# A change to a kernel

A Trainium2 kernel in Tile for eight cores. Each change is traced through the code before it is run; then its result is given, and at the end why.

## The inputs

From the reference program:

~~~python
kernel_name = 'mk_adaln_d1_jaxref_r8_d2fa8e'
~~~

The reference program's inputs, by name, type and shape, before any split over the cores:

~~~text
L0_attn_x: bfloat16 [2, 512, 256]
L0_attn_w_qkv: bfloat16 [256, 768]
L0_attn_w_o: bfloat16 [256, 256]
L0_attn_dw1: bfloat16 [256, 1, 4, 128]
L0_attn_qkw: bfloat16 [1, 4, 128, 4, 16]
L0_attn_dd_w: bfloat16 [256, 1, 64]
L0_ffn_router_w: bfloat16 [256, 8]
L0_ffn_gate_w: bfloat16 [8, 256, 256]
L0_ffn_up_w: bfloat16 [8, 256, 256]
L0_ffn_down_w: bfloat16 [8, 256, 256]
L0_ffn_shared_gate_w: bfloat16 [256, 256]
L0_ffn_shared_up_w: bfloat16 [256, 256]
L0_ffn_shared_down_w: bfloat16 [256, 256]
L0_c: bfloat16 [2, 256]
L0_wmod: bfloat16 [256, 1536]
~~~

## The kernel

This version passes the check below.

~~~python
import numpy as np
from concourse import mybir, bass
from concourse.libnrt import PhysicalAddress, get_dma_mask_from_physical, logical_to_physical_core_id
F32 = mybir.dt.float32
F16 = mybir.dt.float16
BF = mybir.dt.bfloat16
U32 = mybir.dt.uint32
ACTF = mybir.ActivationFunctionType
ALU = mybir.AluOpType
AX = mybir.AxisListType
POOL = mybir.EngineType.Pool
NODE = 128
def input_shard_spec():
    return {"L0_attn_x": ("core_a", ("core_b", "hbm"), None), "L0_c": ("core_a", None)}
def peers(arm):
    base = (arm.logical - arm.logical % 8) % NODE
    return arm.logical % 8, [
        logical_to_physical_core_id(base + r, arm.node_id_4, trn_type="TRN2") for r in range(8)
    ]
def send(src_phys, dst_phys, mask, src, dst, sem):
    legal = get_dma_mask_from_physical(src_phys, dst_phys)
    mask &= legal
    pa = PhysicalAddress.from_phys(dst_phys)
    return bass.RemoteDMATransfer(
        dma_engine_mask=mask, srcs=[src], dsts=[bass.Dst(dst, rid=pa.rid, pnc=pa.pnc, write_sem=sem)]
    )
def bc(ap, axis, n):
    u = ap.unsqueeze(axis)
    shape = list(u.shape)
    shape[axis] = n
    return u.to_broadcast(shape)
def kernel(tc, ins, outs):
    nc = tc.nc
    with (
        tc.sbuf_pool(name="sb", bufs=1) as sb,
        tc.sbuf_pool(name="wk", bufs=2) as wk,
        tc.sbuf_pool(name="wk4", bufs=4) as wk4,
        tc.psum_pool(name="ps", bufs=1) as ps,
    ):
        got = [
            sb.tile([128, 4, 768], F16, name="rq"),
            sb.tile([128, 4, 128], F16, name="rA"),
            sb.tile([128, 4, 128], F16, name="rB"),
            sb.tile([128, 4, 256], F16, name="ro"),
            sb.tile([128, 8, 256], BF, name="fin"),
        ]
        zz = sb.tile([128, 512], F16, name="zz")
        ones = sb.tile([128, 128], F32, name="ones")
        nc.gpsimd.memset(ones[:], 1.0)
        nc.vector.memset(got[4][:, 0:5, :], 0.0)
        nc.gpsimd.memset(got[4][:, 5:8, :], 0.0)
        nc.vector.memset(zz[:], 0.0)
        with tc.collective(replica_groups=[list(range(8))], shared_outs=[t[:] for t in got], sems=5) as cc:
            with tc.manual_schedule():
                body(tc, nc, cc, ins, outs, sb, wk, wk4, ps, got, zz, ones)
def body(tc, nc, cc, ins, outs, sb, wk, wk4, ps, got, zz, ones):
    pe, dve, act, pool, sp = nc.tensor, nc.vector, nc.scalar, nc.gpsimd, nc.sync
    rq, rA, rB, ro, fin = got
    x, c = ins["L0_attn_x"], ins["L0_c"]
    psL = lambda: ps.tile([128, 512], F32, tag="L", bufs=3, name="psL")
    psU = lambda: ps.tile([128, 512], F32, tag="U", bufs=2, name="psU")
    psO = lambda: ps.tile([128, 512], F32, tag="O", bufs=2, name="psO")
    psM = lambda: ps.tile([128, 512], F32, tag="M", bufs=1, name="psM")
    xt = sb.tile([128, 256], BF, name="xt")
    cT = sb.tile([128, 2], BF, name="cT")
    wmod = sb.tile([128, 2, 1536], BF, name="wmod")
    dw1 = sb.tile([128, 2, 512], BF, name="dw1")
    wqkv = sb.tile([128, 2, 768], BF, name="wqkv")
    qkw = sb.tile([128, 4, 64], BF, name="qkw")
    ddw = sb.tile([128, 2, 64], BF, name="ddw")
    wo = sb.tile([128, 2, 256], BF, name="wo")
    rw = sb.tile([128, 2, 8], BF, name="rw")
    wmv = ins["L0_wmod"][:, :].rearrange("(k p) f -> p k f", p=128)
    sp.dma_start(out=xt[:], in_=x[0])
    with nc.allow_non_contiguous_dma(reason="tiny"):
        act.dma_start(out=cT[:], in_=c[0].rearrange("(k p) -> p k", p=128))
    sp.dma_start(out=wmod[:, :, 0:512], in_=wmv[:, :, 0:512])
    act.dma_start(out=dw1[:], in_=ins["L0_attn_dw1"][:, :, :, :].rearrange("(k p) g c f -> p k (g c f)", p=128))
    sp.dma_start(out=wqkv[:], in_=ins["L0_attn_w_qkv"][:, :].rearrange("(k p) f -> p k f", p=128))
    with nc.allow_non_contiguous_dma(reason="small rows"):
        sp.dma_start(out=qkw[:], in_=ins["L0_attn_qkw"][0].rearrange("c k i n -> k c (i n)"))
        sp.dma_start(out=ddw[:], in_=ins["L0_attn_dd_w"][:, 0, :].rearrange("(k p) m -> p k m", p=128))
        sp.dma_start(out=rw[:], in_=ins["L0_ffn_router_w"][:, :].rearrange("(k p) f -> p k f", p=128))
    sp.dma_start(out=wo[:], in_=ins["L0_attn_w_o"][:, :].rearrange("(k p) f -> p k f", p=128))
    sp.dma_start(out=wmod[:, :, 512:1536], in_=wmv[:, :, 512:1536])
    def warm(n, cols=512):
        t = psM()
        for _ in range(n):
            pe.matmul(t[:, 0:cols], lhsT=zz[:, 0:128], rhs=zz[:, 0:cols], start=True, stop=True)
    warm(6)
    mhalf = sb.tile([128, 4], F32, name="mhalf")
    id32 = sb.tile([128, 128], F32, name="id32")
    idf = sb.tile([128, 128], F16, name="idf")
    idb = sb.tile([128, 128], BF, name="idb")
    cm = sb.tile([128, 128], BF, name="cm")
    iot = sb.tile([128, 8], F32, name="iot")
    onef = sb.tile([128, 128], F16, name="onef")
    scr = sb.tile([128, 1], F32, name="scr")
    Sel = sb.tile([128, 8, 128], F16, name="Sel")
    pool.memset(mhalf[:], -0.5)
    sel = dict(pattern=[[-1, 128]], base=0, channel_multiplier=1)
    pool.affine_select(out=id32[:], in_=ones[:], compare_op=ALU.is_equal, fill=0.0, **sel)
    act.activation(scr[:], ones[:, 0:1], ACTF.Gelu_apprx_tanh)
    pool.memset(cm[:], 0.0)
    pool.affine_select(out=cm[:], in_=cm[:], compare_op=ALU.is_ge, fill=-1.0e30, **sel)
    pool.iota(iot[:], pattern=[[1, 8]], base=0, channel_multiplier=0, allow_small_or_imprecise_dtypes=True)
    pool.memset(onef[:], 1.0)
    sq = sb.tile([128, 4, 2, 17], F32, name="sq")
    pool.memset(sq[:, :, :, 16:17], 16e-6)
    dve.tensor_copy(idf[:], id32[:])
    dve.tensor_copy(idb[:], id32[:])
    dve.tensor_copy(Sel[:].rearrange("p a (h n) -> p a h n", n=16), bc(idf[:].rearrange("p (a n) -> p a n", n=16), 2, 8))
    def ln_stats(src, nm):
        st = sb.tile([128, 6], F32, name=nm + "st")
        mv = sb.tile([128, 2], F32, name=nm + "mv")
        rs = sb.tile([128, 1], F32, name=nm + "rs")
        dve.bn_stats(st[:], src)
        dve.bn_aggr(mv[:], st[:])
        dve.tensor_scalar(rs[:], mv[:, 1:2], 1e-5, None, ALU.add)
        pool.tensor_tensor(rs[:], rs[:], mhalf[:, 0:1], ALU.pow)
        return mv, rs
    mv1, rs1 = ln_stats(xt[:], "a")
    th = sb.tile([128, 2], F32, name="th")
    ch = sb.tile([128, 2], F32, name="ch")
    s32 = sb.tile([128, 2], F32, name="s32")
    r1 = sb.tile([128, 2], F32, name="r1")
    sp3 = sb.tile([128, 2, 3], BF, name="sp3")
    act.activation(th[:], cT[:], ACTF.Tanh, scale=0.5)
    dve.tensor_scalar(ch[:], cT[:], 0.5, None, ALU.mult)
    dve.scalar_tensor_tensor(s32[:], th[:], 1.0, ch[:], ALU.add, ALU.mult)
    dve.tensor_copy(sp3[:, :, 0], s32[:])
    xn = sb.tile([128, 256], F32, name="xn")
    dve.tensor_sub(sp3[:, :, 1], s32[:], sp3[:, :, 0])
    dve.tensor_scalar(xn[:], xt[:], mv1[:, 0:1], rs1[:], ALU.subtract, ALU.mult)
    dve.tensor_sub(r1[:], s32[:], sp3[:, :, 0])
    dve.tensor_sub(sp3[:, :, 2], r1[:], sp3[:, :, 1])
    modc = sb.tile([128, 12], F32, name="modc")
    pm = psU()
    for blk in range(4):
        for k in range(2):
            pe.matmul(pm[:, blk * 2 : blk * 2 + 2], lhsT=wmod[:, k, blk * 128 : blk * 128 + 128], rhs=sp3[:, k, 0:2],
                      start=k == 0, stop=k == 1)
    ptk = [psL(), psL()]
    for k in range(2):
        pe.transpose(ptk[k][:, 0:128], xn[:, k * 128 : (k + 1) * 128], id32[:])
    dve.tensor_reduce(modc[:, 0:4], pm[:, 0:8].rearrange("p (a b) -> p a b", b=2), AX.X, ALU.add)
    dve.tensor_scalar(modc[:, 2:4], modc[:, 2:4], 1.0, None, ALU.add)
    sa, ca, sb2, cb = modc[:, 0:2], modc[:, 2:4], modc[:, 6:8], modc[:, 8:10]
    hT = sb.tile([128, 2, 128], F16, name="hT")
    act.activation(hT[:, 0, :], ptk[0][:, 0:128], ACTF.Identity, bias=sa[:, 0:1], scale=ca[:, 0:1])
    dve.tensor_scalar(hT[:, 1, :], ptk[1][:, 0:128], ca[:, 1:2], sa[:, 1:2], ALU.mult, ALU.add)
    warm(2)
    wqk = sb.tile([128, 2, 2, 256], BF, name="wqk")
    for a in range(2):
        for k in range(2):
            (pool, dve)[k].tensor_copy(wqk[:, k, a, :].rearrange("p (h n) -> p h n", n=16),
                                       wqkv[:, k, a * 256 : a * 256 + 256].rearrange("p (n h) -> p h n", h=16))
    dwh = sb.tile([128, 4, 128], F16, name="dwh")
    for a in range(2):
        pt = psL()
        for ci in range(2):
            c0 = (2 * a + ci) * 128
            for k in range(2):
                pe.matmul(pt[:, ci * 128 : (ci + 1) * 128], lhsT=dw1[:, k, c0 : c0 + 128], rhs=hT[:, k, :],
                          start=k == 0, stop=k == 1)
        act.activation(dwh[:, 2 * a : 2 * a + 2, :].rearrange("p a t -> p (a t)"), pt[:, 0:256], ACTF.Gelu_apprx_tanh)
    wd = [psU(), psU()]
    pdd = psO()
    for k in range(2):
        pe.matmul(pdd[:, 0:64], lhsT=hT[:, k, :], rhs=ddw[:, k, :], start=k == 0, stop=k == 1)
    pv = psL()
    for k in range(2):
        pe.matmul(pv[:, 0:256], lhsT=hT[:, k, :], rhs=wqkv[:, k, 512:768].rearrange("p (n h) -> p h n", h=16),
                  start=k == 0, stop=k == 1)
    for ci in range(4):
        pe.matmul(wd[ci // 2][:, ci % 2 * 64 : ci % 2 * 64 + 64], lhsT=dwh[:, ci, :], rhs=qkw[:, ci, :],
                  start=True, stop=True)
    pay = sb.tile([128, 768], F16, name="pay")
    pqk = [psL(), psL()]
    for which in range(2):
        for j in range(2):
            for k in range(2):
                pe.matmul(pqk[which][:, j * 128 : (j + 1) * 128], lhsT=wqk[:, k, which, 128 * j : 128 * j + 128],
                          rhs=hT[:, k, :], start=k == 0, stop=k == 1)
    warm(8)
    dd = sb.tile([128, 2, 2, 16], F32, name="dd")
    act.activation(dd[:].rearrange("p a b m -> p (a b m)"), pdd[:, 0:64], ACTF.Tanh)
    act.copy(pay[:, 512:768], pv[:, 0:256])
    act.activation(pay[:, 0:256], pqk[0][:, 0:256], ACTF.Copy, scale=0.25)
    act.copy(pay[:, 256:512], pqk[1][:, 0:256])
    def exchange(i, src, to=(0, 1, 2, 3)):
        for arm in tc.SwitchCoreId([POOL], n=4 * NODE):
            me, phys = peers(arm)
            gg, b = me % 4, me // 4
            cc.remote_dma_fused([
                send(phys[me], phys[b * 4 + j], 0xF << (4 * j), src(j), got[i][:, gg, :], cc.sems[i].sem)
                for j in to
            ])
    W = [w[:, 0:128].rearrange("p (c i n) -> p c i n", i=4, n=16) for w in wd]
    Am = sb.tile([128, 4, 2, 2, 64], F16, name="Am")
    ss = sb.tile([128, 4, 2], F32, name="ss")
    rr = sb.tile([128, 4, 2], F32, name="rr")
    w1 = sb.tile([128, 4, 2, 16], F32, name="w1")
    w2 = sb.tile([128, 4, 2, 16], F32, name="w2")
    pr = [[sb.tile([128, 2, 16, 16], F32, name=f"pr{a}{i}") for i in range(2)] for a in range(2)]
    tt = sb.tile([128, 2, 256], F32, name="tt")
    def rms(a):
        cs = slice(2 * a, 2 * a + 2)
        dve.tensor_copy(w1[:, cs], W[a][:, :, 0:2, :])
        dve.tensor_mul(sq[:, cs, :, 0:16], w1[:, cs], w1[:, cs])
        dve.tensor_reduce(ss[:, cs], sq[:, cs], AX.X, ALU.add)
        for i in (1, 0):
            pool.tensor_tensor(rr[:, cs, i], ss[:, cs, i], mhalf[:, 0:2], ALU.pow)
        dve.tensor_scalar(w2[:, cs], W[a][:, :, 2:4, :], 4.0, None, ALU.mult)
    def outer(a, i):
        cs = slice(2 * a, 2 * a + 2)
        u1, u2 = w1[:, cs, i, :], w2[:, cs, i, :]
        o_, i_ = (u2, u1) if a == 0 else (u1, u2)
        dve.tensor_mul(pr[a][i][:], bc(o_, 3, 16), bc(i_, 2, 16))
    def mix(a):
        for ci in range(2):
            act.activation(tt[:, ci, :], pr[a][1][:, ci].rearrange("p m n -> p (m n)"), ACTF.Copy,
                           scale=rr[:, 2 * a + ci, 1:2])
            dg = tt[:, ci, 0:256:17]
            pool.tensor_add(dg, dg, dd[:, a, ci])
            dve.scalar_tensor_tensor(Am[:, :, a, ci, :], pr[a][0][:, ci].rearrange("p (g m) n -> p g (m n)", g=4),
                                     rr[:, 2 * a + ci, 0:1], tt[:, ci, :].rearrange("p (g f) -> p g f", g=4),
                                     ALU.mult, ALU.add)
    exchange(0, lambda j: pay[:])
    rms(0)
    dve.tensor_scalar(dd[:, :, 0, :], dd[:, :, 0, :], 1.0, None, ALU.add)
    outer(0, 1)
    outer(0, 0)
    mix(0)
    AT = sb.tile([128, 4, 128], F16, name="AT")
    pa = [psL(), psL()]
    for j in range(4):
        pe.matmul(pa[j // 2][:, j % 2 * 128 : j % 2 * 128 + 128], lhsT=Am[:, j, 0].rearrange("p c f -> p (c f)"),
                  rhs=idf[:], start=True, stop=True)
    warm(10)
    act.copy(AT[:, 0:2].rearrange("p j t -> p (j t)"), pa[0][:, 0:256])
    act.activation(scr[:], ones[:, 0:1], ACTF.Exp)
    dve.tensor_copy(AT[:, 2:4].rearrange("p j t -> p (j t)"), pa[1][:, 0:256])
    exchange(1, lambda j: AT[:, j, :])
    rms(1)
    outer(1, 1)
    outer(1, 0)
    mix(1)
    exchange(2, lambda j: Am[:, j, 1].rearrange("p c f -> p (c f)"))
    cc.wait_inc(cc.sems[0], 16, acquire=[rq[:]])
    cc.wait_inc(cc.sems[1], 16, acquire=[rA[:]])
    qT = lambda r, j: rq[:, r, j * 128 : (j + 1) * 128]
    kT = lambda r, j: rq[:, r, 256 + j * 128 : 384 + j * 128]
    kT_ = lambda n, j: rq[:, 0:n, 256 + j * 128 : 384 + j * 128]
    vv = lambda r: rq[:, r, 512:768]
    kx = sb.tile([128, 2, 4, 512], F16, name="kx")
    qx = [sb.tile([128, 2, 4, 128], F16, name=f"qx{r}") for r in range(4)]
    vx = [sb.tile([128, 4, 256], F16, name=f"vx{r}") for r in range(4)]
    op = sb.tile([128, 4, 256], F16, name="op")
    ats = {}
    def selp(r, ci, ps_=psM, on_dve=False):
        pa = ps_()
        for m in range(4):
            pe.matmul(pa[:, m * 128 : (m + 1) * 128], lhsT=Sel[:, ci * 4 + m, :], rhs=rA[:, r, :],
                      start=True, stop=True)
        at = wk4.tile([128, 4, 128], F16, name="at")
        (dve.tensor_copy if on_dve else act.copy)(at[:].rearrange("p m t -> p (m t)"), pa[:])
        ats[r, ci] = at
    def mult(r, ci, eng1=dve):
        src, dst = ((qT, qx[r][:, :, :, :]), (kT, kx[:, :, :, r * 128 : (r + 1) * 128]))[ci]
        for j in range(2):
            (eng1 if j else dve).tensor_mul(dst[:, j], bc(src(r, j), 1, 4), ats[r, ci][:])
    def buildv(r, n, eng):
        eng.tensor_mul(
            vx[r][:, n, :].rearrange("p (h m) -> p h m", m=16),
            vv(r).rearrange("p (h m) -> p h m", m=16), bc(rB[:, r, 64 + n * 16 : 80 + n * 16], 1, 16))
    class Item:
        pass
    plan = [(0, (0, 1), 0), (1, (0, 1), 1), (1, (2, 3), 1)] + [(2, (n,), 2) for n in range(4)]
    plan += [(3, (n,), 3) for n in range(4)] + [(0, (2, 3), 4)]
    part0 = sb.tile([128, 256], F16, name="part0")
    items = []
    for i, (r, hs_, g) in enumerate(plan):
        t = Item()
        t.r, t.hs, t.g, t.na = r, hs_, g, len(hs_)
        t.ext, t.nb, t.w = (r + 1) * 128, r + 1, (r + 1) * 128 * len(hs_)
        t.first = i == 0 or plan[i - 1][2] != g
        t.last = i == len(plan) - 1 or plan[i + 1][2] != g
        items.append(t)
    def logits(t):
        t.pl = psL()
        for a, n in enumerate(t.hs):
            c0 = a * t.ext
            for j in range(2):
                pe.matmul(t.pl[:, c0 : c0 + t.ext], lhsT=qx[t.r][:, j, n, :], rhs=kT_(t.nb, j), start=j == 0, stop=False)
            for j in range(2):
                pe.matmul(t.pl[:, c0 : c0 + t.ext], lhsT=qT(t.r, j), rhs=kx[:, j, n, 0 : t.ext], start=False, stop=False)
            pe.matmul(t.pl[:, c0 + t.r * 128 : c0 + t.ext], lhsT=idb[:], rhs=cm[:], start=False, stop=True)
        t.ng = wk4.tile([128, 2], F32, name="ng")
        t.su = wk4.tile([128, 2], F32, name="su")
        t.P = wk4.tile([128, 512], F16, name="P")
    def rowmax(t):
        dve.tensor_reduce(t.ng[:, 0 : t.na], t.pl[:, 0 : t.w].rearrange("p (a s) -> p a s", a=t.na), AX.X, ALU.max,
                          negate=True)
    def expo(t):
        for a in range(t.na):
            cs = slice(a * t.ext, (a + 1) * t.ext)
            act.activation(t.P[:, cs], t.pl[:, cs], ACTF.Exp, bias=t.ng[:, a : a + 1], scale=1.0,
                           accum_out=t.su[:, a : a + 1])
    def diag(t):
        ri = wk4.tile([128, 2], F32, name="ri")
        dve.reciprocal(ri[:, 0 : t.na], t.su[:, 0 : t.na])
        t.dg = wk4.tile([128, 2, 128], F16, name="dg")
        pool.affine_select(out=t.dg[:, 0 : t.na, :], in_=bc(ri[:, 0 : t.na], 2, 128), compare_op=ALU.is_equal,
                           fill=0.0, pattern=[[0, t.na], [-1, 128]], base=0, channel_multiplier=1)
    def transp(t):
        pp = psM()
        for a in range(t.na):
            for b in range(t.nb):
                bs = slice(a * t.ext + b * 128, a * t.ext + (b + 1) * 128)
                pe.matmul(pp[:, bs], lhsT=t.P[:, bs], rhs=t.dg[:, a, :], start=True, stop=True)
        t.PT = wk4.tile([128, 512], F16, name="PT")
        act.copy(t.PT[:, 0 : t.w], pp[:, 0 : t.w])
    def pv_(t):
        t.pu = psU()
        t.o = psO()[:, 0:256] if t.first else items[items.index(t) - 1].o
        if t.g == 4:
            pe.matmul(t.o, lhsT=idf[:], rhs=part0[:], start=True, stop=False)
        for a, n in enumerate(t.hs):
            for b in range(t.nb):
                bs = slice(a * t.ext + b * 128, a * t.ext + (b + 1) * 128)
                pe.matmul(t.pu[:, a * 256 : a * 256 + 256], lhsT=t.PT[:, bs], rhs=vv(b), start=b == 0, stop=b == t.nb - 1)
                for j in range(2):
                    js = slice(j * 128, (j + 1) * 128)
                    pe.matmul(t.o[:, js], lhsT=vx[b][:, n, js], rhs=t.PT[:, bs],
                              start=t.first and a == 0 and b == 0 and j == 0 and t.g != 4, stop=False)
    def zmul(t):
        t.Z = wk4.tile([128, 2, 256], F16, name="Z")
        n0 = t.hs[0]
        dve.tensor_mul(
            t.Z[:, 0 : t.na, :].rearrange("p a (h m) -> p a h m", m=16),
            t.pu[:, 0 : t.na * 256].rearrange("p (a h m) -> p a h m", a=t.na, m=16),
            bc(rB[:, t.r, n0 * 16 : (n0 + t.na) * 16].rearrange("p (a m) -> p a m", m=16), 2, 16))
        t.zs = [t.Z[:, a, :] for a in range(t.na)]
        if not t.first:
            t.zs = items[items.index(t) - 1].zs + t.zs
        if not t.last and len(t.zs) == 2:
            zs = wk4.tile([128, 256], F16, name="zs")
            dve.tensor_add(zs[:], t.zs[0], t.zs[1])
            t.zs = [zs[:]]
    def zadd(t):
        if not t.last:
            return
        for i, z in enumerate(t.zs):
            for j in range(2):
                js = slice(j * 128, (j + 1) * 128)
                pe.matmul(t.o[:, js], lhsT=z[:, js], rhs=idf[:], start=False, stop=i == len(t.zs) - 1 and j == 1)
        act.copy(part0[:] if t.g == 0 else op[:, t.r, :], t.o)
    gate = sb.tile([128, 2, 2], F32, name="gate")
    gt = sb.tile([128, 2, 2], F32, name="gt")
    wor = sb.tile([128, 2, 256], F16, name="wor")
    woT = sb.tile([128, 2, 256], F16, name="woT")
    gab = sb.tile([128, 256], F32, name="gab")
    rgab = sb.tile([128, 256], F32, name="rgab")
    dgb = sb.tile([128, 2, 128], F16, name="dgb")
    dgr = sb.tile([128, 2, 128], F16, name="dgr")
    rgb = sb.tile([128, 2], F32, name="rgb")
    ga, gb = gate[:, 0, :], gate[:, 1, :]
    def side0():
        pm = psM()
        for blk in range(4, 12):
            for k in range(2):
                pe.matmul(pm[:, blk * 3 : blk * 3 + 3], lhsT=wmod[:, k, blk * 128 : blk * 128 + 128],
                          rhs=sp3[:, k, :], start=k == 0, stop=k == 1)
        dve.tensor_reduce(modc[:, 4:12], pm[:, 12:36].rearrange("p (a b) -> p a b", b=3), AX.X, ALU.add)
        dve.tensor_scalar(modc[:, 8:10], modc[:, 8:10], 1.0, None, ALU.add)
    def side1():
        raw = modc[:].rearrange("p (a b) -> p a b", a=2)[:, :, 4:6]
        pool.tensor_scalar(gt[:], raw, 0.0, 0.5, ALU.is_ge, ALU.mult)
        pool.tensor_scalar(gate[:], raw, 0.25, None, ALU.max)
        pool.tensor_tensor(gt[:], gt[:], gate[:], ALU.add)
        pool.tensor_scalar(gate[:], raw, -0.25, -0.25, ALU.min, ALU.add)
        pool.tensor_tensor(gate[:], gt[:], gate[:], ALU.add)
    def side2():
        dve.reciprocal(rgb[:], gb)
        for k in range(2):
            pool.tensor_scalar(wor[:, k, :].rearrange("p (h n) -> p h n", n=16),
                               wo[:, k, :].rearrange("p (n h) -> p h n", h=16), ga[:, k : k + 1], None, ALU.mult)
            pool.affine_select(out=dgb[:, k, :], in_=gb[:, k : k + 1].to_broadcast([128, 128]),
                               compare_op=ALU.is_equal, fill=0.0, **sel)
            pool.affine_select(out=dgr[:, k, :], in_=rgb[:, k : k + 1].to_broadcast([128, 128]),
                               compare_op=ALU.is_equal, fill=0.0, **sel)
    def side3():
        pw = psL()
        for j in range(2):
            for k in range(2):
                pe.matmul(pw[:, j * 256 + k * 128 : j * 256 + (k + 1) * 128], lhsT=wor[:, k, 128 * j : 128 * j + 128],
                          rhs=idf[:], start=True, stop=True)
        act.copy(woT[:].rearrange("p a b -> p (a b)"), pw[:])
    def side4():
        pg = psL()
        for k in range(2):
            pe.matmul(pg[:, k * 128 : (k + 1) * 128], lhsT=onef[:], rhs=dgb[:, k, :], start=True, stop=True)
        act.copy(gab[:], pg[:, 0:256])
        pr_ = psL()
        for k in range(2):
            pe.matmul(pr_[:, k * 128 : (k + 1) * 128], lhsT=onef[:], rhs=dgr[:, k, :], start=True, stop=True)
        act.copy(rgab[:], pr_[:, 0:256])
    def front(t):
        logits(t)
        rowmax(t)
        expo(t)
    vq = [(0, 0), (0, 1), (1, 0), (1, 1), (1, 2), (1, 3), (0, 2), (0, 3)] + [(r, n) for r in (2, 3) for n in range(4)]
    def vchunk(k):
        for _ in range(k):
            if vq:
                r, n = vq.pop(0)
                buildv(r, n, pool)
    I = items
    N = len(items)
    selp(0, 0, psL)
    selp(0, 1, on_dve=True)
    selp(1, 0, psL)
    selp(1, 1, psL)
    mult(0, 0)
    mult(0, 1, pool)
    logits(I[0])
    mult(1, 0)
    mult(1, 1, pool)
    cc.wait_inc(cc.sems[2], 16, acquire=[rB[:]])
    rowmax(I[0])
    expo(I[0])
    logits(I[1])
    selp(2, 0, psU)
    selp(2, 1, psO)
    vchunk(2)
    diag(I[0])
    rowmax(I[1])
    transp(I[0])
    mult(2, 0)
    expo(I[1])
    logits(I[2])
    mult(2, 1)
    vchunk(2)
    pv_(I[0])
    rowmax(I[2])
    diag(I[1])
    expo(I[2])
    logits(I[3])
    transp(I[1])
    zmul(I[0])
    rowmax(I[3])
    vchunk(2)
    diag(I[2])
    expo(I[3])
    extra = {
        1: [lambda: selp(3, 0)],
        2: [lambda: mult(3, 0), lambda: selp(3, 1)],
        3: [lambda: mult(3, 1)],
        4: [side0],
        5: [side1],
        6: [side2],
        9: [side3],
        10: [side4],
    }
    wgu = sb.tile([128, 9, 2, 2, 256], BF, name="wgu")
    wdn = sb.tile([128, 9, 2, 256], BF, name="wdn")
    pool.tensor_copy(wgu[0:1, :, :, :, 0], rA[0:1, 0, 0:36].rearrange("p (a b c) -> p a b c", a=9, b=2))
    pool.tensor_copy(wdn[0:1, :, :, 0], rA[0:1, 0, 0:18].rearrange("p (a b) -> p a b", a=9))
    for j, nm in enumerate(("gate", "up")):
        for k in range(2):
            sp.dma_start(
                out=wgu[:, 0:8, k, j, :],
                in_=ins[f"L0_ffn_{nm}_w"][:, k * 128 : (k + 1) * 128, :].rearrange("e p f -> p e f"),
            )
        sp.dma_start(
            out=wgu[:, 8, :, j, :], in_=ins[f"L0_ffn_shared_{nm}_w"][:, :].rearrange("(k p) f -> p k f", p=128)
        )
    for k in range(2):
        sp.dma_start(
            out=wdn[:, 0:8, k, :],
            in_=ins["L0_ffn_down_w"][:, k * 128 : (k + 1) * 128, :].rearrange("e p f -> p e f"),
        )
    sp.dma_start(out=wdn[:, 8, :, :], in_=ins["L0_ffn_shared_down_w"][:, :].rearrange("(k p) f -> p k f", p=128))
    for i in range(1, N):
        t = I[i]
        if i + 2 < N:
            diag(I[i + 2])
        vchunk(2)
        if i >= 2:
            zmul(I[i - 1])
        if i + 3 < N:
            logits(I[i + 3])
            rowmax(I[i + 3])
        if i + 1 < N:
            transp(I[i + 1])
        if i + 3 < N:
            expo(I[i + 3])
        pv_(t)
        zadd(I[i - 1])
        for f in extra.get(i, []):
            f()
    exchange(3, lambda j: op[:, j, :], (1, 2, 3))
    zmul(items[-1])
    zadd(items[-1])
    exchange(3, lambda j: op[:, j, :], (0,))
    cc.wait_inc(cc.sems[3], 16, acquire=[ro[:]])
    py = psU()
    pe.matmul(py[:, 0:256], lhsT=idb[:], rhs=xt[:], start=True, stop=False)
    warm(4)
    for s_ in range(4):
        for j in range(2):
            pe.matmul(py[:, 0:256], lhsT=ro[:, s_, j * 128 : (j + 1) * 128], rhs=woT[:, j, :], start=False,
                      stop=s_ == 3 and j == 1)
    warm(2)
    x2 = sb.tile([128, 256], F32, name="x2")
    x2g = sb.tile([128, 256], F16, name="x2g")
    xn2 = sb.tile([128, 256], F16, name="xn2")
    mv2, rs2 = ln_stats(py[:, 0:256], "b")
    act.copy(x2[:], py[:, 0:256])
    dve.tensor_scalar(xn2[:], x2[:], mv2[:, 0:1], rs2[:], ALU.subtract, ALU.mult)
    h2T = sb.tile([128, 2, 128], F16, name="h2T")
    ptk = [psL(), psL()]
    for k in range(2):
        pe.matmul(ptk[k][:, 0:128], lhsT=xn2[:, k * 128 : (k + 1) * 128], rhs=idf[:], start=True, stop=True)
    act.activation(h2T[:, 0, :], ptk[0][:, 0:128], ACTF.Identity, bias=sb2[:, 0:1], scale=cb[:, 0:1])
    dve.tensor_scalar(h2T[:, 1, :], ptk[1][:, 0:128], cb[:, 1:2], sb2[:, 1:2], ALU.mult, ALU.add)
    warm(1)
    plg = psL()
    for k in range(2):
        pe.matmul(plg[:, 0:8], lhsT=h2T[:, k, :], rhs=rw[:, k, :], start=k == 0, stop=k == 1)
    psh = psO()
    for k in range(2):
        pe.matmul(psh[:], lhsT=h2T[:, k, :], rhs=wgu[:, 8, k].rearrange("p a b -> p (a b)"), start=k == 0, stop=k == 1)
    warm(1)
    lg = sb.tile([128, 8], F32, name="lg")
    mx = sb.tile([128, 8], F32, name="mx")
    ix = sb.tile([128, 8], U32, name="ix")
    ixf = sb.tile([128, 1], F32, name="ixf")
    oh = sb.tile([128, 8], F16, name="oh")
    sc = sb.tile([128, 1], F32, name="sc")
    hs = sb.tile([128, 2], F32, name="hs")
    dve.tensor_copy(lg[:], plg[:, 0:8])
    dve.max(mx[:], lg[:])
    act.activation(sc[:], mx[:, 0:1], ACTF.Tanh, scale=0.5)
    dve.max_index(ix[:], mx[:], lg[:])
    dve.tensor_copy(ixf[:], ix[:, 0:1])
    dve.tensor_scalar(oh[:], iot[:], ixf[:], None, ALU.is_equal)
    mb = sb.tile([128, 8, 128], F16, name="mb")
    hxe = sb.tile([128, 8, 2, 128], F16, name="hxe")
    pmk = [psL(), psL(), psM(), psO()]
    for q in range(4):
        for e in range(2):
            pe.matmul(pmk[q][:, e * 128 : (e + 1) * 128],
                      lhsT=oh[:, 2 * q + e : 2 * q + e + 1].to_broadcast([128, 128]), rhs=idf[:], start=True, stop=True)
    tsh = sb.tile([128, 256], F32, name="tsh")
    hsh = sb.tile([128, 256], F16, name="hsh")
    for q in range(4):
        es = slice(2 * q, 2 * q + 2)
        act.copy(mb[:, es, :].rearrange("p e t -> p (e t)"), pmk[q][:, 0:256])
        for k in range(2):
            dve.tensor_mul(hxe[:, es, k, :], bc(h2T[:, k, :], 1, 2), mb[:, es, :])
    act.activation(tsh[:], psh[:, 0:256], ACTF.Tanh, scale=0.5)
    dve.tensor_scalar(hs[:, 0:1], sc[:], 0.25, 0.25, ALU.mult, ALU.add)
    dve.scalar_tensor_tensor(hs[:, 1:2], hs[:, 0:1], 2.0, hs[:, 0:1], ALU.mult, ALU.mult)
    dve.scalar_tensor_tensor(tsh[:], tsh[:], 1.0, psh[:, 0:256], ALU.add, ALU.mult)
    dve.scalar_tensor_tensor(hsh[:], tsh[:], 0.5, psh[:, 256:512], ALU.mult, ALU.mult)
    dve.tensor_mul(x2g[:], x2[:], rgab[:])
    def ffn_in(pt, j, es):
        for e in es:
            for k in range(2):
                pe.matmul(pt[:, 0:256], lhsT=hxe[:, e, k, :], rhs=wgu[:, e, k, j, :],
                          start=e == 0 and k == 0, stop=e == 7 and k == 1)
    pgt, pup = psU(), psU()
    ffn_in(pgt, 0, range(8))
    tse = sb.tile([128, 256], F32, name="tse")
    gse = sb.tile([128, 256], F32, name="gse")
    hse = sb.tile([128, 256], F16, name="hse")
    seT = sb.tile([128, 2, 128], F16, name="seT")
    act.activation(tse[:], pgt[:, 0:256], ACTF.Tanh, scale=hs[:, 0:1])
    dve.tensor_scalar(gse[:], pgt[:, 0:256], hs[:, 1:2], None, ALU.mult)
    dve.scalar_tensor_tensor(gse[:], tse[:], 1.0, gse[:], ALU.add, ALU.mult)
    shT = sb.tile([128, 2, 128], F16, name="shT")
    pht = psL()
    for k in range(2):
        pe.matmul(pht[:, k * 128 : (k + 1) * 128], lhsT=hsh[:, k * 128 : (k + 1) * 128], rhs=idf[:], start=True, stop=True)
    act.copy(shT[:].rearrange("p a b -> p (a b)"), pht[:, 0:256])
    ffn_in(pup, 1, range(8))
    pf = psO()
    pe.matmul(pf[:, 0:256], lhsT=idf[:], rhs=x2g[:], start=True, stop=False)
    for k in range(2):
        pe.matmul(pf[:, 0:256], lhsT=shT[:, k, :], rhs=wdn[:, 8, k, :], start=False, stop=False)
    ptk = [psL(), psL()]
    for k in range(2):
        ks = slice(k * 128, (k + 1) * 128)
        dve.tensor_mul(hse[:, ks], gse[:, ks], pup[:, ks])
        pe.matmul(ptk[k][:, 0:128], lhsT=hse[:, ks], rhs=idf[:], start=True, stop=True)
        act.copy(seT[:, k, :], ptk[k][:, 0:128])
    warm(1)
    hxd = sb.tile([128, 2, 8, 128], F16, name="hxd")
    for k in range(2):
        for es in (slice(0, 4), slice(4, 8)):
            dve.tensor_mul(hxd[:, k, es, :], bc(seT[:, k, :], 1, 4), mb[:, es, :])
    for k in range(2):
        for e in range(8):
            pe.matmul(pf[:, 0:256], lhsT=hxd[:, k, e, :], rhs=wdn[:, e, k, :], start=False, stop=e == 7 and k == 1)
    y = sb.tile([128, 256], BF, name="y")
    dve.tensor_mul(y[:], pf[:, 0:256], gab[:])
    for arm in tc.SwitchCoreId([POOL], n=4 * NODE):
        me, phys = peers(arm)
        cc.remote_dma_fused([send(phys[me], phys[0], 0xFFFF, y[:], fin[:, me, :], cc.sems[4].sem)])
        if me == 0:
            cc.wait_inc(cc.sems[4], 96, acquire=[fin[:]])
    sp.dma_start(out=outs[0][:, :, :].flatten_outer_dims().rearrange("(r p) d -> p r d", p=128), in_=fin[:])
~~~

## The check

Each version is built for the chip and then run in the instruction-level simulator with its race detector on. The run must end, and the outputs must be finite and agree with the reference within bounds. A version can fail by a data race, a semaphore race, a deadlock, NaN or inf, wrong values, a read of memory that it has not written, or a refusal by the build. The simulator fills memory that was never written with NaN and refuses most reads of bytes that still belong to an earlier tile. Tile gives a tile its slot at its first write; tiles of one tag take their slots in the order in which the code first writes them, while other ready work may be reordered; a deadlock over slots is found when the kernel is built.

## Change 1, to the kernel above

~~~diff
--- before.py
+++ after.py
@@ -203,35 +203,44 @@
     w1 = sb.tile([128, 4, 2, 16], F32, name="w1")
     w2 = sb.tile([128, 4, 2, 16], F32, name="w2")
     pr = [[sb.tile([128, 2, 16, 16], F32, name=f"pr{a}{i}") for i in range(2)] for a in range(2)]
-    tt = sb.tile([128, 2, 256], F32, name="tt")
+    tt = [sb.tile([128, 2, 256], F32, name=f"tt{a}") for a in range(2)]
     def rms(a):
         cs = slice(2 * a, 2 * a + 2)
         dve.tensor_copy(w1[:, cs], W[a][:, :, 0:2, :])
         dve.tensor_mul(sq[:, cs, :, 0:16], w1[:, cs], w1[:, cs])
         dve.tensor_reduce(ss[:, cs], sq[:, cs], AX.X, ALU.add)
+        dve.tensor_scalar(w2[:, cs], W[a][:, :, 2:4, :], 4.0, None, ALU.mult)
+    def rpow(a):
+        cs = slice(2 * a, 2 * a + 2)
         for i in (1, 0):
             pool.tensor_tensor(rr[:, cs, i], ss[:, cs, i], mhalf[:, 0:2], ALU.pow)
-        dve.tensor_scalar(w2[:, cs], W[a][:, :, 2:4, :], 4.0, None, ALU.mult)
     def outer(a, i):
         cs = slice(2 * a, 2 * a + 2)
         u1, u2 = w1[:, cs, i, :], w2[:, cs, i, :]
         o_, i_ = (u2, u1) if a == 0 else (u1, u2)
         dve.tensor_mul(pr[a][i][:], bc(o_, 3, 16), bc(i_, 2, 16))
-    def mix(a):
+    def mix1(a):
         for ci in range(2):
-            act.activation(tt[:, ci, :], pr[a][1][:, ci].rearrange("p m n -> p (m n)"), ACTF.Copy,
+            act.activation(tt[a][:, ci, :], pr[a][1][:, ci].rearrange("p m n -> p (m n)"), ACTF.Copy,
                            scale=rr[:, 2 * a + ci, 1:2])
-            dg = tt[:, ci, 0:256:17]
+            dg = tt[a][:, ci, 0:256:17]
             pool.tensor_add(dg, dg, dd[:, a, ci])
+    def mix0(a):
+        for ci in range(2):
             dve.scalar_tensor_tensor(Am[:, :, a, ci, :], pr[a][0][:, ci].rearrange("p (g m) n -> p g (m n)", g=4),
-                                     rr[:, 2 * a + ci, 0:1], tt[:, ci, :].rearrange("p (g f) -> p g f", g=4),
+                                     rr[:, 2 * a + ci, 0:1], tt[a][:, ci, :].rearrange("p (g f) -> p g f", g=4),
                                      ALU.mult, ALU.add)
     exchange(0, lambda j: pay[:])
     rms(0)
+    rpow(0)
     dve.tensor_scalar(dd[:, :, 0, :], dd[:, :, 0, :], 1.0, None, ALU.add)
     outer(0, 1)
     outer(0, 0)
-    mix(0)
+    mix1(0)
+    rms(1)
+    rpow(1)
+    mix0(0)
+    outer(1, 1)
     AT = sb.tile([128, 4, 128], F16, name="AT")
     pa = [psL(), psL()]
     for j in range(4):
@@ -239,13 +248,12 @@
                   rhs=idf[:], start=True, stop=True)
     warm(10)
     act.copy(AT[:, 0:2].rearrange("p j t -> p (j t)"), pa[0][:, 0:256])
-    act.activation(scr[:], ones[:, 0:1], ACTF.Exp)
     dve.tensor_copy(AT[:, 2:4].rearrange("p j t -> p (j t)"), pa[1][:, 0:256])
     exchange(1, lambda j: AT[:, j, :])
-    rms(1)
-    outer(1, 1)
     outer(1, 0)
-    mix(1)
+    mix1(1)
+    act.activation(scr[:], ones[:, 0:1], ACTF.Exp)
+    mix0(1)
     exchange(2, lambda j: Am[:, j, 1].rearrange("p c f -> p (c f)"))
     cc.wait_inc(cc.sems[0], 16, acquire=[rq[:]])
     cc.wait_inc(cc.sems[1], 16, acquire=[rA[:]])
@@ -274,6 +282,22 @@
         eng.tensor_mul(
             vx[r][:, n, :].rearrange("p (h m) -> p h m", m=16),
             vv(r).rearrange("p (h m) -> p h m", m=16), bc(rB[:, r, 64 + n * 16 : 80 + n * 16], 1, 16))
+    def selh(r, ci, h, ps_, on_dve=False):
+        pa = ps_()
+        for m in range(2):
+            pe.matmul(pa[:, m * 128 : (m + 1) * 128], lhsT=Sel[:, ci * 4 + 2 * h + m, :], rhs=rA[:, r, :],
+                      start=True, stop=True)
+        at = sb.tile([128, 2, 128], F16, tag="ah", bufs=4, name="ah")
+        (dve.tensor_copy if on_dve else act.copy)(at[:].rearrange("p m t -> p (m t)"), pa[:, 0:256])
+        ats[r, ci, h] = at
+    def multh(r, ci, h, split=False):
+        hs = slice(2 * h, 2 * h + 2)
+        dst = (qx[r][:, :, hs, :], kx[:, :, hs, r * 128 : (r + 1) * 128])[ci]
+        src = rq[:, r, ci * 256 : ci * 256 + 256].rearrange("p (j t) -> p j t", j=2)
+        at = ats[r, ci, h]
+        for eng, js in ((dve, slice(0, 1)), (pool, slice(1, 2))) if split else ((dve, slice(0, 2)),):
+            n = js.stop - js.start
+            eng.tensor_mul(dst[:, js], bc(src[:, js], 2, 2), bc(at[:], 1, n))
     class Item:
         pass
     plan = [(0, (0, 1), 0), (1, (0, 1), 1), (1, (2, 3), 1)] + [(2, (n,), 2) for n in range(4)]
@@ -418,33 +442,39 @@
                 buildv(r, n, pool)
     I = items
     N = len(items)
-    selp(0, 0, psL)
-    selp(0, 1, on_dve=True)
-    selp(1, 0, psL)
-    selp(1, 1, psL)
-    mult(0, 0)
-    mult(0, 1, pool)
+    selh(0, 0, 0, psU)
+    selh(0, 1, 0, psO, on_dve=True)
+    selh(1, 0, 0, psU)
+    selh(1, 1, 0, psO)
+    multh(0, 0, 0)
+    multh(0, 1, 0, True)
     logits(I[0])
-    mult(1, 0)
-    mult(1, 1, pool)
+    multh(1, 0, 0)
+    selh(0, 1, 1, psM)
+    rowmax(I[0])
+    multh(1, 1, 0, True)
+    expo(I[0])
+    selh(1, 0, 1, psU)
+    logits(I[1])
+    selh(1, 1, 1, psO)
     cc.wait_inc(cc.sems[2], 16, acquire=[rB[:]])
-    rowmax(I[0])
-    expo(I[0])
-    logits(I[1])
-    selp(2, 0, psU)
-    selp(2, 1, psO)
     vchunk(2)
     diag(I[0])
+    multh(0, 1, 1)
+    multh(1, 0, 1)
     rowmax(I[1])
     transp(I[0])
+    expo(I[1])
+    multh(1, 1, 1)
+    selp(2, 0, psU)
+    selp(2, 1, psO, on_dve=True)
+    logits(I[2])
     mult(2, 0)
-    expo(I[1])
-    logits(I[2])
+    pv_(I[0])
+    vchunk(2)
+    diag(I[1])
+    rowmax(I[2])
     mult(2, 1)
-    vchunk(2)
-    pv_(I[0])
-    rowmax(I[2])
-    diag(I[1])
     expo(I[2])
     logits(I[3])
     transp(I[1])
@@ -460,6 +490,8 @@
         4: [side0],
         5: [side1],
         6: [side2],
+        7: [lambda: selh(0, 0, 1, psM)],
+        8: [lambda: multh(0, 0, 1)],
         9: [side3],
         10: [side4],
     }
~~~

### Trace

1. Hunks in order.
 - `tt` becomes two tiles `tt0`/`tt1`, each [128, 2, 256] F32 (2 KiB per partition). `rms` loses its pow loop to `rpow`. `mix` splits into `mix1` (`tt`, `dd`) and `mix0` (`Am`). `rms(1)`, `rpow(1)` and `outer(1, 1)` move ahead of the `AT` matmuls.
 - The dummy `ACTF.Exp` on `scr` moves after `mix1(1)`.
 - New `selh`/`multh` work on two of the four heads, with SBUF tag `ah`, bufs=4, 512 B per slot.
 - The opening is rewritten: half selects use PSUM tags U, O and M, and `selp(2, 1)` copies out on DVE.
 - `extra` gains key 7, `selh(0, 0, 1, psM)`, and key 8, `multh(0, 0, 1)`.

2. Is `rr` ready before `mix1(0)`? `rms(0)` writes `ss[:, 0:2]`, `rpow(0)` writes `rr[:, 0:2, i]`, and `mix1(0)` reads `rr[:, 2 * a + ci, 1:2]`. All stand in that order. For a=1, `rms(1)` writes `w1[:, 2:4]`, `w2[:, 2:4]`, `sq[:, 2:4]` and `ss[:, 2:4]`, which are disjoint from a=0. Column 16 of `sq` comes from the early `pool.memset(sq[:, :, :, 16:17], 16e-6)`. The pow stays on pool with SBUF operands; the reads of `W[a]` in PSUM are on DVE. Correct as written.

3. Does the `mix` split lose an input? `mix0(0)` reads `pr[0][0]` from `outer(0, 0)` and `tt[0]` from `mix1(0)`, both earlier. `mix0(1)` reads `tt[1]` from `mix1(1)`, whose inputs `pr[1][1]` and `rr[:, 2:4]` are written by `outer(1, 1)` and `rpow(1)`. `pr[1][0]` comes from `outer(1, 0)` before it. The `dd` +1 runs once, before `mix1(0)`. Semaphores 0 to 2 keep one exchange each, and the waits are unchanged; `rB`'s first reader, `vchunk(2)`, still follows the wait on sems[2].

4. Shapes in `multh`. `dst[:, js]` for q is [128, n, 2, 128], and for k it is `kx[:, js, hs, r*128:...]`, also [128, n, 2, 128]. `bc(src[:, js], 2, 2)` gives [128, n, 2, 128], and `bc(at[:], 1, n)` gives [128, n, 2, 128]. All agree for n=1 and n=2. The pool half reads only SBUF, so the no-PSUM rule for GpSimd stands. The select index `ci * 4 + 2 * h + m` runs 0 to 7 inside `Sel`'s 8 rows.

5. Slots of `ah`. The order is (0,0,0), (0,1,0), (1,0,0), (1,1,0) filling four. The fifth, (0,1,1), needs a slot: `multh(0, 0, 0)` has already read (0,0,0). The sixth, (1,0,1), follows `multh(0, 1, 0)`. The seventh, (1,1,1), follows `multh(1, 0, 0)`. The eighth, (0,0,1), comes at i=7, after every earlier reader. No cycle.

6. PSUM slots. U in first-write order: `pm`, `wd[0]`, `wd[1]`, selh(0,0,0), selh(1,0,0), selh(1,0,1), selp(2,0), `I[0].pu`. Each tile's copy-out precedes the write that is two later: `W[1]` ends at `rms(1)`, now earlier. O: `pdd`, selh(0,1,0), selh(1,1,0), selh(1,1,1), selp(2,1), `I[0].o`, each copied at once by its own `selh`/`selp`. M has one slot: selh(0,1,1) is copied before `transp(I[0])` writes, and at i=7 `selh(0, 0, 1, psM)` follows `transp(I[8])`, whose copy is issued inside `transp`. L: `logits(I[3])` needs `I[0].pl`, finished at `expo(I[0])`. The tags do not lock.

7. Are the opening logits fed?
 - `I[0]` is (0, (0, 1)): it reads `qx[0][:, :, 0:2]` and `kx` block 0 heads 0–1, from `multh(0, 0, 0)` and `multh(0, 1, 0)`, both earlier.
 - `I[1]` is (1, (0, 1)): `multh(1, 0, 0)` and `multh(1, 1, 0, True)` precede `logits(I[1])`.
 - `I[2]` is (1, (2, 3)): `multh(0, 1, 1)`, `multh(1, 0, 1)` and `multh(1, 1, 1)` all precede `logits(I[2])`.
 - `I[3]` is (2, (0,)): `mult(2, 0)` and `mult(2, 1)` precede `logits(I[3])`.

8. Loop middle trip. The plan has 3 + 4 + 4 + 1 = 12 items, so N=12. At i=4 the loop issues `logits(I[7])`, item (3, (0,)). `mult(3, 0)` ran in the extras of i=2 and `mult(3, 1)` in those of i=3. Those inputs are in place.

9. Who writes `qx[0][:, :, 2:4]` before its first read? Formerly the opening `mult(0, 0)` wrote all four heads; that line is removed. Now only `multh(0, 0, 1)` writes heads 2 and 3 of `qx[0]`, from key 8 of `extra`. Its reader is the last item, `plan += ... + [(0, (2, 3), 4)]`, index 11. The loop issues it with `if i + 3 < N: logits(I[i + 3])`; i + 3 = 11 falls at i=8, and 11 < 12 holds.

10. Order inside trip i=8: `diag(I[10])`, `vchunk(2)`, `zmul(I[7])`, `logits(I[11])`, `rowmax(I[11])`, `transp(I[9])`, `expo(I[11])`, `pv_(I[8])`, `zadd(I[7])`, and only then `for f in extra.get(i, []): f()`, which is `multh(0, 0, 1)`. The first matmul of `logits(I[11])` has `lhsT=qx[t.r][:, j, n, :]` with r=0, n=2, so it reads `qx[0][:, 0, 2, :]` before anything wrote those bytes.

11. Could dependency tracking put the write first? The code traces the read before the write, so the only tracked relation is write-after-read: the multiply waits for the matmul. The body also runs under `tc.manual_schedule()`. Could older data lie there? `qx0` is a `bufs=1` tile in `sb` under its own name, and no other line writes its heads 2–3. The bytes are unwritten, hence NaN-filled, and the read is certain on every schedule.

12. Remaining places. SBUF growth is about 4 KiB (2 KiB for `tt`, 2 KiB for `ah`), and the large tiles (`wgu` 18 KiB, `wdn` 9 KiB, `kx` 8 KiB) leave wide room below roughly 208 KiB. The `Exp` move changes only a scratch value. The `kx` block 0 heads 2–3 that `I[11]` also uses are written by `multh(0, 1, 1)` in the opening.

13. Weighing: the one fault is the off-by-one trip. `logits(I[11])` at i=8 reads heads 2–3 of `qx[0]` one step before `multh(0, 0, 1)` writes them. NaN in the logits would follow, but the read of unwritten memory is met first. The forecast is failure by a read of never-written memory, with a NaN report as the nearest alternative.

Verdict before the run: it reads memory that it has not written, or goes out of bounds (chance of passing: 3 in 100).

### Result

The version read memory that it had not written, or went out of bounds.

~~~text
concourse.bass_interp.WorkerFailure: Worker process crashed during simulation: 1 (exit code 1), 2 (exit code 1), 3 (exit code 1), 4 (exit code 1), 5 (exit code 1), 6 (exit code 1), 7 (exit code 1), 8 (exit code 1)
Worker 1 raised RuntimeError: Attempt to read data for sbuf tensor qx0_1872 (id: 60) accessed memory that's uninitialized
(The other workers' errors are in this exception's `raised`, and on stderr.)
~~~

## Trying a fix

Steps 9 and 10 found this fault: `qx0_1872` (id: 60) in Worker 1's message is the tile `qx0`, whose heads 2–3 `logits(I[11])` reads at i=8 before key 8's `multh(0, 0, 1)`. All eight workers crashed; only Worker 1's error is printed.

~~~diff
--- before.py
+++ after.py
@@ -490,7 +490,6 @@
         4: [side0],
         5: [side1],
-        6: [side2],
-        7: [lambda: selh(0, 0, 1, psM)],
-        8: [lambda: multh(0, 0, 1)],
+        6: [side2, lambda: selh(0, 0, 1, psM)],
+        7: [lambda: multh(0, 0, 1)],
         9: [side3],
         10: [side4],
~~~

The multiply now ends trip 7, so both heads are written before `logits(I[11])` in trip 8. The select moves to trip 6, after `transp(I[7])` has copied the one M slot out and before `transp(I[8])` needs it. The eighth `ah` tile takes a slot whose opening reader is long past, and no space is added. The remaining risk is a fault in the attention tail or later that the crash hid; the traced slots and operands show none. Chance of passing: 93 in 100.

The patched version passed the check.

The pass confirms that putting the multiply in trip 7 closes the unwritten read, and that the slots of tags M and `ah` serve the new order; it was not run on a chip. The patch cures the fault by moving two calls one trip earlier; the select now takes the one M slot before `transp(I[8])` instead of after it. The split and the deferral into the loop stay; what it gives up is one trip of that deferral. The rest of the change passed only together with the patch, so no hunk is proven alone.

## Why change 1 failed

The deciding rule is that a read that needs a write's data must follow that write in code order; otherwise tracking can only hold the write behind the read. It comes from the code and the stated check, and the runs bear it out. Before the change the opening `mult(0, 0)` wrote all four heads of `qx[0]`, so no place in the loop mattered to the last item.

A chip would be harmed too (not run): the matmul would take whatever SBUF held there as query data and give wrong logits.

The trace in hindsight. The forecast was right, and by the real cause. Steps 9 and 10 decided it; step 11 rightly excludes another writer.

Step 6 is false in one clause: of the O list from `pdd` to `I[0].o` it says "each copied at once by its own `selh`/`selp`". That holds for the four select tiles; `pdd` is read by the `ACTF.Tanh` into `dd`, and `I[0].o` is copied by `act.copy` in `zadd`. The slot conclusion is not affected, and the patched version built and ran.

The first result settles that the unwritten read is reported first, before any NaN. The pass shows no second fault behind it.

To carry over. When a whole-tile write is split and one part is deferred into a software-pipelined loop, find the trip in which the look-ahead (`i + 3` here) reads that part, and check whether the deferred call stands before or after the read within that trip.
